# A change to a kernel

A Trainium2 kernel in raw Bass. Each change is traced through the code before it is run; then its result is given, and at the end why.

## The inputs

From the reference program:

~~~python
kernel_name = 'mk_flamingo_gated_d2_seqx_r8_2ea24b'
~~~

The reference program's inputs, by name, type and shape:

~~~text
x: float32 [32, 56, 128]
ctx_768: float32 [32, 1500, 96]
g_xattn: float32 [2]
g_ffn: float32 [2]
L0_xattn_ln1_g: float32 [128]
L0_xattn_ln1_b: float32 [128]
L0_xattn_ln2_g: float32 [96]
L0_xattn_ln2_b: float32 [96]
L0_xattn_Wq: float32 [128, 128]
L0_xattn_bq: float32 [128]
L0_xattn_Wk: float32 [96, 128]
L0_xattn_bk: float32 [128]
L0_xattn_Wv: float32 [96, 128]
L0_xattn_bv: float32 [128]
L0_xattn_Wo: float32 [128, 128]
L0_xattn_bo: float32 [128]
L0_ffn_k0: bool [256, 512]
L0_ffn_k1: bool [512, 512]
L0_ffn_k2: bool [512, 128]
L0_ffn_s0: float32 []
L0_ffn_s1: float32 []
L0_ffn_s2: float32 []
L1_xattn_Wq: float32 [128, 1024]
L1_xattn_Wk: float32 [96, 1024]
L1_xattn_Wv: float32 [96, 1024]
L1_xattn_Wo: float32 [1024, 128]
L1_xattn_bo: float32 [128]
L1_ffn_gate_kernel: float32 [128, 16]
L1_ffn_gate_bias: float32 [16]
L1_ffn_w_gate: float32 [16, 128, 64]
L1_ffn_w_up: float32 [16, 128, 64]
L1_ffn_w_down: float32 [16, 64, 128]
L1_ffn_sw_gate: float32 [128, 128]
L1_ffn_sw_up: float32 [128, 128]
L1_ffn_sw_down: float32 [128, 128]
~~~

## The kernel

This version passes the check below. Parts that the changes do not touch are left out, as marked.

~~~python
import concourse.bass as bass
from concourse import mybir
from contextlib import ExitStack
def flamingo_two_layer_kernel(nc, a, out):
    fp32, bf16, fp16, u8 = mybir.dt.float32, mybir.dt.bfloat16, mybir.dt.float16, mybir.dt.uint8
    ALU = mybir.AluOpType
    ACT = mybir.ActivationFunctionType
    AX = mybir.AxisListType
    NB, S, D = a["x"].shape
    NK, C = a["ctx_768"].shape[1:]
    C1 = C + 1
    TOK = NB * S
    G = 4
    GT = TOK // G
    GB = NB // G
    J = 12
    KP = NK // J
    H, DH = 16, 64
    HH = H // 2
    HQ = HH * S
    E0 = a["L0_xattn_Wq"].shape[1]
    MT = 112
    NT = GT // MT
    KC = NK // 3
    FF = a["L0_ffn_k1"].shape[0]
    FT = FF // 128
    NE = a["L1_ffn_w_gate"].shape[0]
    ME = a["L1_ffn_w_gate"].shape[2]
    NP = NE // 2
    EPS = 1e-05
    NGATE = 27
    MAXAT = [(0, 1), (2,), (3, 4), (5,), (6, 7), (8,), (9, 10), (11,), (), (), (), ()]
    ORDER = [NP] + list(range(NP))
    UN = 2 * J
    NATW = C1 + 1
    ctx = ExitStack()
    with ctx:
        def sb(name, shape, dt=fp32):
            return ctx.enter_context(nc.sbuf_tensor(name, shape, dt))
        def sem(name):
            return ctx.enter_context(nc.semaphore(name))
        def wait(eng, s, value):
            if not isinstance(value, int) or value > 0:
                eng.wait_ge(s, value)
        ps = ctx.enter_context(nc.psum_tensor("ps", [128, 8, 512], fp32))
        def bank16(n, dt):
            return ps[:, n, :].bitcast(dt)
        AU = sb("AU", [128, NB, 2, HQ])
        AUhi = AU[:, :, :, :].bitcast(bf16)
# ... lines 50 to 57 left out
        def carver(flat, at):
            pos = [at]
            def carve(words, dt=fp32, rows=128):
                v = flat[0:rows, pos[0]:pos[0] + words]
                pos[0] += words
                return v if dt == fp32 else v.bitcast(dt)
            return carve
        carve = carver(work[:, :], 0)
        raw = [carve(J * C, rows=KP) for _ in range(2)]
        nat_hi = [carve(J * NATW // 2, bf16, KP).rearrange("p (j c) -> p j c", j=J) for _ in range(2)]
        nat_lo = [carve(J * NATW // 2, fp16, KP).rearrange("p (j c) -> p j c", j=J) for _ in range(2)]
        T_hi = [carve(J * 64, bf16).rearrange("p (j k) -> p j k", j=J) for _ in range(2)]
        T_lo = [carve(J * 64, fp16).rearrange("p (j k) -> p j k", j=J) for _ in range(2)]
        P = [carve(HQ, rows=KP) for _ in range(4)]
# ... lines 72 to 85 left out
        SLOT = 2 * HQ
# ... lines 87 to 100 left out
        A0_hi = carve((TOK + 128) // 2, bf16)
        A0_lo = carve((TOK + 128) // 2, fp16)
# ... lines 103 to 143 left out
        mx = sb("mx", [MT, NT, 3])
        mneg = sb("mneg", [MT, NT], bf16)
        mx0 = sb("mx0", [S, 3])
        mneg0 = sb("mneg0", [128, 1], bf16)
        names = """w_in pass const prep_pe prep_ev prep_misc gates
            ln_mean ln_xc ln_sq ln_var ln_ve ln_rs ln_bc ln_xn
            x1 q0 qT a0 a0hi a0lo
            stA smA rsA x2 natA_hi natA_lo fillA fevA maxA redA negA mtA rowA qkA expA ploA pvA uA
# ... lines 152 to 156 left out
        s_rawC = [sem(f"s_rawC{n}") for n in range(2)]
# ... lines 158 to 184 left out
        NL = 16 * (len(loads) + len(loads2))
# ... lines 186 to 190 left out
            def load_a(b, k):
                wait(eng, s["natA_lo"], b - 1)
                eng.dma_start(raw[k], ctx_v[b]).then_inc(s_rawA[k], 16)
# ... lines 194 to 203 left out
            def load_c(b, k):
                wait(eng, s["natC_lo"], b - 1)
                eng.dma_start(raw[k], ctx_v[b]).then_inc(s_rawC[k], 16)
# ... lines 207 to 223 left out
        def _(eng):
# ... lines 225 to 228 left out
            for t in (idf, idb, idh):
                eng.memset(t[:, :], 0.0).then_inc(s["const"], 1)
                n += 1
            eng.memset(lower[:, :, :], 1.0).then_inc(s["const"], 1)
            eng.memset(spread[:, :], 0.0).then_inc(s["const"], 1)
            for k in range(2):
                eng.memset(nat_hi[k][:, :, C:C1], 1.0).then_inc(s["const"], 1)
                eng.memset(nat_lo[k][:, :, C:C1], 0.0).then_inc(s["const"], 1)
                eng.memset(T_hi[k], 0.0).then_inc(s["const"], 1)
                eng.memset(T_lo[k], 0.0).then_inc(s["const"], 1)
            eng.memset(mneg0[:, :], 0.0).then_inc(s["const"], 1)
            eng.memset(A0_hi[:, TOK:TOK + 128], 0.0).then_inc(s["const"], 1)
            n += 1 + 1 + 8 + 2
            eng.wait_ge(s["const"], n)
            for t in (idf, idb, idh):
                eng.affine_select(out=t[:, :], in_=t[:, :], compare_op=ALU.not_equal, fill=1.0,
                                  base=0, pattern=[[-1, 128]], channel_multiplier=1).then_inc(s["const"], 1)
            eng.affine_select(out=spread[:, :], in_=spread[:, :], compare_op=ALU.not_equal, fill=1.0,
                              base=-C, pattern=[[0, C]], channel_multiplier=1).then_inc(s["const"], 1)
            eng.affine_select(out=lower[:, :, :], in_=lower[:, :, :], compare_op=ALU.is_ge, fill=0.0,
                              base=-1, pattern=[[1, NE], [-1, NE]], channel_multiplier=0)\
               .then_inc(s["const"], 1)
            def ln_power(n):
                eng.wait_ge(s["ln_ve"], n + 1)
                eng.tensor_tensor(rstd[:, :], rstd[:, :], nhalf[0:MT, :].to_broadcast([MT, NT]), ALU.pow)\
                   .then_inc(s["ln_rs"], 1)
# ... lines 255 to 257 left out
            def rstd_a(b):
                eng.wait_ge(s["smA"], 7 * b + 7)
                eng.tensor_tensor(sm[:, 4, :], sm[:, 4, :], nhalf[0:KP, :].to_broadcast([KP, J]), ALU.pow).then_inc(s["rsA"], 1)
            def split(b, k, hi, lo):
                src = raw[k].rearrange("p (j c) -> p j c", j=J)
                eng.sem_inc(s["pass"], 1)
                eng.tensor_copy(nat_hi[k][:, :, 0:C], src).then_inc(hi, 1)
                eng.wait_ge(hi, b + 1)
                eng.tensor_tensor(nat_lo[k][:, :, 0:C], src, nat_hi[k][:, :, 0:C], ALU.subtract)\
                   .then_inc(lo, 1)
            def prep_a(b, k):
                rstd_a(b)
                eng.wait_ge(s["x2"], b + 1)
                wait(eng, s["pvA"], b - 1)
                split(b, k, s["natA_hi"], s["natA_lo"])
            prep_a(0, 0)
            prep_a(1, 1)
            with eng.Fori(1, NB // 2) as i:
# ... lines 276 to 281 left out
                   .then_inc(s["zrow"], 1)
                eng.wait_ge(s["zrow"], g + 1)
                ln_power(2 * G + 2 * g + 1)
            def prep_c(b, k):
                eng.wait_ge(s_rawC[k], 16 * (b // 2) + 16 if isinstance(b, int) else b * 8 + (16 - 8 * k))
                wait(eng, s["pvC"], UN * (b - 1))
                split(b, k, s["natC_hi"], s["natC_lo"])
            eng.wait_ge(s["pvA"], NB)
            prep_c(0, 0)
            prep_c(1, 1)
            with eng.Fori(1, NB // 2) as i:
                for k in range(2):
                    prep_c(2 * i + k, k)
            eng.wait_ge(s["pvC"], UN * NB)
            eng.memset(pairsel, 1.0).then_inc(s["sel"], 1)
            eng.wait_ge(s["sel"], 1)
# ... lines 298 to 308 left out
        def _(eng):
            for dst, src in loads2:
                eng.dma_start(dst, src).then_inc(s["w_in"], 16)
            eng.wait_ge(s["w_in"], NL)
            eng.activation(rows[:, 0:4], rows[:, 0:4], ACT.Tanh).then_inc(s["gates"], 1)
            def ln_square(n):
                eng.wait_ge(s["ln_xc"], n + 1)
                eng.activation(sqv[:, :], xc[:, :], ACT.Square).then_inc(s["ln_sq"], 1)
            with eng.Fori(0, G) as g:
# ... lines 318 to 322 left out
                eng.activation(A0_hi[0:C1, bass.ds(g * GT, GT)], ps[0:C1, 3, 0:GT], ACT.Copy)\
                   .then_inc(s["a0hi"], 1)
            def fill_evac(src_bank, q, k, sig):
                T, dt = (T_hi, bf16) if q < 2 else (T_lo, fp16)
                src = bank16(src_bank, dt)[0:C1, 0:6 * 128].rearrange("p (j k) -> p j k", j=6)
                eng.activation(T[k][0:C1, 6 * (q % 2):6 * (q % 2) + 6, 0:KP], src[:, :, 0:KP], ACT.Copy)\
                   .then_inc(sig, 1)
            def fills_a(b, k):
                for q in range(4):
                    eng.wait_ge(s["fillA"], 4 * b + q + 1)
                    fill_evac((4, 7)[q % 2], q, k, s["fevA"])
            def body_a(b, k, more):
                for u in range(2):
                    eng.wait_ge(s["qkA"], 2 * b + u + 1)
                    wait(eng, s["pvA"], b - 1)
                    slot = 2 * k + u
                    eng.activation(P[slot][:, 0:6 * S], ps[0:KP, u, 0:6 * S], ACT.Exp).then_inc(s["expA"], 1)
                if more:
                    fills_a(b + 1, 1 - k)
                eng.wait_ge(s["pvA"], b + 1)
                eng.activation(U0[:, bass.ds(b * S, S)], ps[0:C1, 3, 0:S], ACT.Copy).then_inc(s["uA"], 1)
            fills_a(0, 0)
            body_a(0, 0, True)
            body_a(1, 1, True)
            with eng.Fori(1, NB // 2 - 1) as i:
                for k in range(2):
                    body_a(2 * i + k, k, True)
            body_a(NB - 2, 0, True)
            body_a(NB - 1, 1, False)
            with eng.Fori(0, G) as g:
                eng.wait_ge(s["oB"], g + 1)
                eng.activation(qT[:, :], ps[:, 2, 0:GT], ACT.Identity, bias=bvA[:, :]).then_inc(s["oTB"], 1)
# ... lines 355 to 370 left out
            def u_evac(b, h):
                eng.wait_ge(s["pvC"], UN * b + J * (h + 1))
                eng.activation(AU[0:C1, b, h, :], ps[0:C1, 3 + h, 0:HQ], ACT.Copy).then_inc(s["uC"], 1)
            def body_c(b, k, first, last):
                for u in range(UN):
                    slot = u % 4
                    eng.wait_ge(s["qkC"], UN * b + u + 1)
                    wait(eng, s["pvC"], UN * b + u - 3)
                    eng.activation(P[slot][:, :], ps[0:KP, u % 3, 0:HQ], ACT.Exp).then_inc(s["expC"], 1)
                    if u == 2 and not first:
                        u_evac(b - 1, 1)
                    if u == J + 2:
                        u_evac(b, 0)
                    if 6 <= u < 10 and not last:
                        q = u - 6
                        eng.wait_ge(s["fillC"], 4 * (b + 1) + q + 1)
                        fill_evac(7, q, 1 - k, s["fevC"])
            for q in range(4):
                eng.wait_ge(s["fillC"], q + 1)
                fill_evac(7, q, 0, s["fevC"])
            body_c(0, 0, True, False)
# ... lines 392 to 396 left out
            with eng.Fori(0, G) as g:
# ... lines 398 to 400 left out
                eng.wait_ge(s["lg"], g + 1)
                eng.activation(gw["e1"], ps[0:MT, 6, 0:NT * NE], ACT.Exp, scale=-1.0).then_inc(s["ge"], 1)
                for i in range(NP + 1):
                    eng.wait_ge(s["gu"], (NP + 1) * g + i + 1)
# ... lines 405 to 411 left out
        def _(eng):
            eng.wait_ge(s["w_in"], NL)
            ev = [0]
            def take():
                eng.wait_ge(s["prep_pe"], ev[0] + 1)
                ev[0] += 1
                return ps[:, ev[0] % 2, :]
            for t in range(4):
                n = min(4, 14 - 4 * t)
                eng.tensor_copy(xT[:, 512 * t:512 * t + 128 * n], take()[:, 0:128 * n]).then_inc(s["prep_ev"], 1)
            eng.tensor_copy(sc[:, :], take()[:, 0:7 + NE]).then_inc(s["prep_ev"], 1)
            eng.tensor_tensor(bvA[:, :], take()[:, 0:1], bv0, ALU.add).then_inc(s["prep_ev"], 1)
            eng.tensor_scalar(wvA[:, :], wv0[:, :], cols[0:C, 2:3], None, ALU.mult).then_inc(s["prep_misc"], 1)
# ... lines 425 to 427 left out
            eng.tensor_scalar(wk0[:, :], wk0[:, :], cols[0:C, 2:3], None, ALU.mult).then_inc(s["prep_misc"], 1)
# ... lines 429 to 433 left out
                    eng.tensor_copy(dst[:, 4 * t:4 * t + 4, :], v[:, :, 0:width]).then_inc(s["prep_ev"], 1)
# ... lines 435 to 442 left out
                eng.tensor_copy(Nh[:, h0:h0 + 7:2, :], v).then_inc(s["prep_ev"], 1)
            eng.tensor_tensor(w0[:, :], k0u[:, 0, :], k0u[:, 1, :], ALU.subtract).then_inc(s["prep_misc"], 1)
            eng.tensor_scalar(w1[:, :, :], k1u, 2.0, -1.0, ALU.mult, ALU.add).then_inc(s["prep_misc"], 1)
            eng.tensor_scalar(w2[:, :, :], k2u, 2.0, -1.0, ALU.mult, ALU.add).then_inc(s["prep_misc"], 1)
            eng.wait_ge(s["prep_ev"], 5)
            eng.tensor_scalar(sx[:, 0:1], sc[:, 4:5], 4.0, None, ALU.mult).then_inc(s["prep_misc"], 1)
            eng.tensor_scalar(sx[:, 1:2], sc[:, 5:6], 2.0, None, ALU.mult).then_inc(s["prep_misc"], 1)
            eng.tensor_tensor(sx[:, 2:3], sc[:, 2:3], sc[:, 6:7], ALU.mult).then_inc(s["prep_misc"], 1)
            eng.wait_ge(s["prep_ev"], ev[0])
            eng.wait_ge(s["prep_misc"], 8)
            def layer_norm(n, src):
                eng.wait_ge(s["ln_mean"], n + 1)
                eng.tensor_tensor(xc[:, :], src, ps[:, 0, 0:GT], ALU.subtract).then_inc(s["ln_xc"], 1)
                eng.wait_ge(s["ln_var"], n + 1)
                eng.tensor_scalar(rstd[:, :], ps[0:MT, 1, 0:NT], EPS, None, ALU.add).then_inc(s["ln_ve"], 1)
                eng.wait_ge(s["ln_bc"], n + 1)
                eng.tensor_tensor(xn[:, :], xc[:, :], ps[:, 0, 0:GT], ALU.mult).then_inc(s["ln_xn"], 1)
                eng.wait_ge(s["ln_xn"], n + 1)
# ... lines 461 to 469 left out
            def stats(b, k):
                eng.wait_ge(s_rawA[k], 16 * (b // 2) + 16 if isinstance(b, int) else b * 8 + (16 - 8 * k))
                src = raw[k].rearrange("p (j c) -> p j c", j=J)
                for j in range(J):
                    eng.bn_stats(st[:, j, :], src[:, j, :]).then_inc(s["stA"], 1)
                eng.wait_ge(s["stA"], J * b + J)
                eng.tensor_tensor(sm[:, 0, :], st[:, :, 1], st[:, :, 4], ALU.add).then_inc(s["smA"], 1)
                eng.tensor_tensor(sm[:, 1, :], st[:, :, 1], st[:, :, 4], ALU.subtract).then_inc(s["smA"], 1)
                eng.tensor_tensor(sm[:, 2, :], st[:, :, 2], st[:, :, 5], ALU.add).then_inc(s["smA"], 1)
                eng.wait_ge(s["smA"], 7 * b + 3)
                eng.scalar_tensor_tensor(sm[:, 3, :], sm[:, 1, :], 0.25, sm[:, 1, :], ALU.mult, ALU.mult)\
                   .then_inc(s["smA"], 1)
                eng.tensor_scalar(sm[:, 4, :], sm[:, 2, :], 1.0 / C, EPS, ALU.mult, ALU.add)\
                   .then_inc(s["smA"], 1)
                eng.tensor_scalar(sm[:, 0, :], sm[:, 0, :], 0.5, None, ALU.mult).then_inc(s["smA"], 1)
                eng.wait_ge(s["smA"], 7 * b + 6)
                eng.tensor_tensor(sm[:, 4, :], sm[:, 4, :], sm[:, 3, :], ALU.add).then_inc(s["smA"], 1)
            def normalise(b, k):
                src = raw[k].rearrange("p (j c) -> p j c", j=J)
                eng.wait_ge(s["rsA"], b + 1)
                for j in range(J):
                    ins = eng.tensor_scalar(src[:, j, :], src[:, j, :], sm[:, 0, j:j + 1], sm[:, 4, j:j + 1],
                                            ALU.subtract, ALU.mult)
                ins.then_inc(s["x2"], 1)
            def maxima_a(b):
                for c in range(3):
                    eng.wait_ge(s["maxA"], 3 * b + c + 1)
                    eng.tensor_reduce(mx0[:, c:c + 1], ps[0:S, 5 + c % 2, 0:KC], AX.X, ALU.max)\
                       .then_inc(s["redA"], 1)
                eng.wait_ge(s["redA"], 3 * b + 3)
                wait(eng, s["mtA"], b)
                eng.tensor_reduce(mneg0[0:S, :], mx0[:, :], AX.X, ALU.max, negate=True).then_inc(s["negA"], 1)
            def row_a(b):
                eng.wait_ge(s["mtA"], b + 1)
                row = A0_hi[C:C1, bass.ds(b * S, S)]
                eng.tensor_tensor(row, bank16(2, bf16)[0:1, 0:S], row, ALU.add).then_inc(s["rowA"], 1)
            def body_a(b, k, more1, more2):
                if more2:
                    stats(b + 2, k)
                for u in range(2):
                    slot = 2 * k + u
                    eng.wait_ge(s["expA"], 2 * b + u + 1)
                    eng.tensor_tensor(P_lo[slot][:, 0:6 * S], P[slot][:, 0:6 * S],
                                      P[slot].bitcast(bf16)[:, 1:12 * S:2], ALU.subtract).then_inc(s["ploA"], 1)
                if more1:
                    maxima_a(b + 1)
                if more2:
                    normalise(b + 2, k)
                if more1:
                    row_a(b + 1)
            stats(0, 0)
            normalise(0, 0)
            stats(1, 1)
            normalise(1, 1)
            maxima_a(0)
            row_a(0)
            body_a(0, 0, True, True)
# ... lines 527 to 534 left out
            with eng.Fori(0, G) as g:
                cs = bass.ds(g * GT, GT)
                eng.wait_ge(s["bcB"], g + 1)
                eng.tensor_tensor(xc[0:C, :], U0[0:C, cs], ps[0:C, 0, 0:GT], ALU.mult).then_inc(s["unB"], 1)
                eng.wait_ge(s["ybB"], g + 1)
                eng.scalar_tensor_tensor(xT[:, cs], yb[:, :], sc[:, 0:1], xT[:, cs], ALU.mult, ALU.add)\
# ... lines 541 to 558 left out
                for h in range(H):
# ... lines 560 to 562 left out
                    eng.tensor_tensor(AUlo[0:C, bs, h // HH, HQ + at:HQ + at + S],
                                      ps[0:C, h % 4, 0:GT].rearrange("p (b q) -> p b q", b=GB),
                                      AUhi[0:C, bs, h // HH, at:at + S], ALU.subtract).then_inc(s["alo"], 1)
            def maximum(g, n):
                eng.wait_ge(s["maxC"], J * g + n + 1)
                eng.tensor_reduce(mx[:, n // 3, n % 3:n % 3 + 1], ps[0:MT, 5 + n % 2, 0:KC], AX.X, ALU.max)\
                   .then_inc(s["redC"], 1)
            def negate(g):
                eng.wait_ge(s["redC"], J * g + J)
                wait(eng, s["mtC"], g)
                eng.tensor_reduce(mneg[:, :], mx[:, :, :], AX.X, ALU.max, negate=True).then_inc(s["negC"], 1)
            def row_c(g, b, h):
                eng.wait_ge(s["mtC"], g + 1)
                eng.tensor_copy(AUhi[C:C1, b, h, 0:HQ], bank16(5, bf16)[0:1, 0:HQ]).then_inc(s["rowC"], 1)
            def body_c(b, k, last):
                for u in range(UN):
                    slot = u % 4
                    eng.wait_ge(s["expC"], UN * b + u + 1)
                    eng.tensor_tensor(P_lo[slot][:, :], P[slot][:, :], P[slot].bitcast(bf16)[:, 1:2 * HQ:2],
                                      ALU.subtract).then_inc(s["ploC"], 1)
                    h, j = u // J, u % J
                    if h == 1 and last:
                        continue
                    for n in MAXAT[j]:
                        maximum(2 * b + h + 1, n)
                    if j == 7:
                        negate(2 * b + h + 1)
                    if j == 9:
                        row_c(2 * b + h + 1, b + h, 1 - h)
            eng.wait_ge(s["zrow"], G)
            for n in range(J):
                maximum(0, n)
            negate(0)
            row_c(0, 0, 0)
            body_c(0, 0, False)
            with eng.Fori(0, NB // 2 - 1) as i:
                body_c(2 * i + 1, 1, False)
                body_c(2 * i + 2, 0, False)
            body_c(NB - 1, 1, True)
            def link(n):
                eng.wait_ge(s["gate"], n)
            eng.wait_ge(s["sumD"], 16)
            eng.reciprocal(recip[:, :], recip[:, :]).then_inc(s["recD"], 1)
            with eng.Fori(0, G) as g:
# ... lines 607 to 624 left out
                n = [0]
                def done(ins):
                    n[0] += 1
                    ins.then_inc(s["gate"], 1)
                    eng.wait_ge(s["gate"], n0 + n[0])
                te = lambda t: t.rearrange("p (t e) -> p t e", t=NT)
# ... lines 631 to 635 left out
                def ranks(v, rank, k, m):
                    v = v.rearrange("p (k m) -> p k m", k=k)
                    sh = [MT, k, m, m]
                    other = v.unsqueeze(2).to_broadcast(sh)
                    own = v.unsqueeze(3).to_broadcast(sh)
                    gt = gw["gt"][:, 0:k * m * m].rearrange("p (k e j) -> p k e j", k=k, e=m)
                    eq = gw["eq"][:, 0:k * m * m].rearrange("p (k e j) -> p k e j", k=k, e=m)
                    done(eng.tensor_tensor(gt, other, own, ALU.is_gt))
                    done(eng.tensor_tensor(eq, other, own, ALU.is_equal))
                    done(eng.tensor_tensor(eq, eq, lower[:, 0:m, 0:m].unsqueeze(1).to_broadcast(sh), ALU.mult))
                    done(eng.tensor_tensor(gt, gt, eq, ALU.add))
                    done(eng.tensor_reduce(rank.rearrange("p (k m) -> p k m", k=k), gt, AX.X, ALU.add))
# ... lines 648 to 687 left out
        def _(eng):
# ... lines 689 to 691 left out
            def give():
                n[0] += 1
                wait(eng, s["prep_ev"], n[0] - 2)
                return ps[:, n[0] % 2, :]
# ... lines 696 to 727 left out
            def layer_norm(n, src):
                eng.matmul(ps[:, 0, 0:GT], mean_w[:, :], src, start=True, stop=True).then_inc(s["ln_mean"], 1)
                eng.wait_ge(s["ln_sq"], n + 1)
                for t in range(NT):
                    mm = eng.matmul(ps[0:MT, 1, t:t + 1], sqv[:, MT * t:MT * t + MT], mean_w[:, 0:1],
                                    start=True, stop=True)
                mm.then_inc(s["ln_var"], 1)
                eng.wait_ge(s["ln_rs"], n + 1)
                for t in range(NT):
                    mm = eng.matmul(ps[:, 0, MT * t:MT * t + MT], rstd[:, t:t + 1].to_broadcast([MT, 128]),
                                    idf[0:MT, 0:MT], start=True, stop=True)
                mm.then_inc(s["ln_bc"], 1)
            with eng.Fori(0, G) as g:
                layer_norm(2 * g, xT[:, bass.ds(g * GT, GT)])
# ... lines 742 to 747 left out
                eng.wait_ge(s["a0lo"], g + 1)
            def fill(dst_bank, q, k, sig):
                src, ident, dt = (nat_hi[k], idb, bf16) if q < 2 else (nat_lo[k], idh, fp16)
                dst = bank16(dst_bank, dt)
                for i in range(6):
                    mm = eng.transpose(dst[0:C1, 128 * i:128 * i + KP], src[:, 6 * (q % 2) + i, 0:C1],
                                       ident[0:KP, 0:KP])
                mm.then_inc(sig, 1)
            def scores(dst, T, j, hi, lo, sig):
                eng.matmul(dst, T_hi[T][0:C1, j, :], hi, start=True, stop=False)
                eng.matmul(dst, T_lo[T][0:C1, j, :], hi, start=False, stop=False)
                mm = eng.matmul(dst, T_hi[T][0:C1, j, :], lo, start=False, stop=True)
                if sig is not None:
                    mm.then_inc(sig, 1)
            def values(dst, k, j, slot, c0, width, sig):
                hi = P[slot].bitcast(bf16)[:, 2 * c0 + 1:2 * (c0 + width):2]
                eng.matmul(dst, nat_hi[k][:, j, 0:C1], hi, start=(j == 0), stop=False)
                eng.matmul(dst, nat_lo[k][:, j, 0:C1], hi, start=False, stop=False)
                mm = eng.matmul(dst, nat_hi[k][:, j, 0:C1], P_lo[slot][:, c0:c0 + width], start=False,
                                stop=(j == J - 1))
                if sig is not None:
                    mm.then_inc(sig, 1)
            def fills_a(b, k):
                for q in range(4):
                    if q % 2 == 0:
                        eng.wait_ge(s["natA_hi" if q == 0 else "natA_lo"], b + 1)
                    wait(eng, s["fevA"], 4 * b + q - 1)
                    fill((4, 7)[q % 2], q, k, s["fillA"])
            def maxima_a(b, k):
                eng.wait_ge(s["fevA"], 4 * b + 2)
                for c in range(3):
                    wait(eng, s["redA"], 3 * b + max(c - 1, 0))
                    eng.matmul(ps[:, 5 + c % 2, 0:KC], A0_hi[0:C1, bass.ds(b * S, 128)],
                               T_hi[k][0:C1, 4 * c:4 * c + 4, 0:KP], start=True, stop=True).then_inc(s["maxA"], 1)
            def shift_a(b):
                eng.wait_ge(s["negA"], b + 1)
                wait(eng, s["rowA"], b)
                eng.transpose(bank16(2, bf16)[0:1, 0:128], mneg0[:, :], idb[:, :]).then_inc(s["mtA"], 1)
            def body_a(b, k, more):
                eng.wait_ge(s["rowA"], b + 1)
                eng.wait_ge(s["fevA"], 4 * b + 4)
                for u in range(2):
                    wait(eng, s["expA"], 2 * b + u - 1)
                    for i in range(6):
                        cs = bass.ds(b * S, S)
                        scores(ps[:, u, S * i:S * i + S], k, 6 * u + i, A0_hi[0:C1, cs], A0_lo[0:C1, cs],
                               s["qkA"] if i == 5 else None)
                if more:
                    fills_a(b + 1, 1 - k)
                    maxima_a(b + 1, 1 - k)
                wait(eng, s["uA"], b)
                for j in range(J):
                    if j % 6 == 0:
                        eng.wait_ge(s["ploA"], 2 * b + j // 6 + 1)
                    values(ps[0:C1, 3, 0:S], k, j, 2 * k + j // 6, S * (j % 6), S, s["pvA"] if j == J - 1 else None)
                if more:
                    shift_a(b + 1)
            eng.wait_ge(s["a0lo"], G)
            fills_a(0, 0)
            maxima_a(0, 0)
            shift_a(0)
            body_a(0, 0, True)
            body_a(1, 1, True)
# ... lines 811 to 816 left out
            with eng.Fori(0, G) as g:
# ... lines 818 to 826 left out
                for m in range(FT):
                    w = w0[:, 128 * m:128 * m + 128]
                    eng.matmul(ps[:, m, 0:GT], w, xh[:, :], start=True, stop=False)
                    eng.matmul(ps[:, m, 0:GT], w, xl[:, :], start=False, stop=True).then_inc(s["h1"], 1)
                for m in range(FT):
                    for k in range(FT):
# ... lines 833 to 837 left out
                        mm = eng.matmul(ps[:, 4 + m, 0:GT], w, hlo[:, k, :], start=False, stop=(k == FT - 1))
                    mm.then_inc(s["h2"], 1)
                for k in range(FT):
                    eng.wait_ge(s["hlo"], 2 * FT * g + FT + k + 1)
                    eng.matmul(ps[:, 0, 0:GT], w2[:, k, :], hf[:, k, :].bitcast(bf16)[:, 1:2 * GT:2],
                               start=(k == 0), stop=False)
                    mm = eng.matmul(ps[:, 0, 0:GT], w2[:, k, :], hlo[:, k, :], start=False, stop=(k == FT - 1))
                mm.then_inc(s["h3"], 1)
                eng.wait_ge(s["xB"], 2 * g + 2)
                layer_norm(2 * G + 2 * g + 1, xT[:, bass.ds(g * GT, GT)])
# ... lines 848 to 853 left out
                eng.wait_ge(s["alo"], H * g + H)
            def fill_c(b, q, k):
                if q % 2 == 0:
                    eng.wait_ge(s["natC_hi" if q == 0 else "natC_lo"], b + 1)
                wait(eng, s["fevC"], 4 * b + q)
                fill(7, q, k, s["fillC"])
            def maximum(b, h, k, n):
                g = 2 * b + h
                if n == 0:
                    wait(eng, s["rowC"], g)
                    eng.wait_ge(s["fevC"], 4 * b + 2)
                wait(eng, s["redC"], J * g + n - 1)
                t, c = n // 3, n % 3
                eng.matmul(ps[0:MT, 5 + n % 2, 0:KC], AUhi[0:C, b, h, MT * t:MT * t + MT],
                           T_hi[k][0:C, 4 * c:4 * c + 4, 0:KP], start=True, stop=True).then_inc(s["maxC"], 1)
            def shift_c(g):
                eng.wait_ge(s["negC"], g + 1)
                for t in range(NT):
                    mm = eng.transpose(bank16(5, bf16)[0:1, MT * t:MT * t + MT], mneg[:, t:t + 1],
                                       idb[0:MT, 0:MT])
                mm.then_inc(s["mtC"], 1)
            def qk(b, k, u):
                h, j = u // J, u % J
                if j == 0:
                    eng.wait_ge(s["rowC"], 2 * b + h + 1)
                    eng.wait_ge(s["fevC"], 4 * b + 4)
                wait(eng, s["expC"], UN * b + u - 2)
                scores(ps[:, u % 3, 0:HQ], k, j, AUhi[0:C1, b, h, 0:HQ], AUlo[0:C1, b, h, HQ:2 * HQ], s["qkC"])
            def body_c(b, k, last):
                for u in range(UN):
                    h, j = u // J, u % J
                    if u + 2 < UN:
                        qk(b, k, u + 2)
                    elif not last:
                        qk(b + 1, 1 - k, u + 2 - UN)
                    if h == 0 or not last:
                        for n in MAXAT[j]:
                            maximum(b + h, 1 - h, (k + h) % 2, n)
                    if j == 0:
                        wait(eng, s["uC"], 2 * b + h - 1)
                    eng.wait_ge(s["ploC"], UN * b + u + 1)
                    values(ps[0:C1, 3 + h, 0:HQ], k, j, u % 4, 0, HQ, s["pvC"])
                    if 4 <= u < 8 and not last:
                        fill_c(b + 1, u - 4, 1 - k)
                    if j == 8 and (h == 0 or not last):
                        shift_c(2 * b + h + 1)
            eng.wait_ge(s["alo"], H * G)
            for q in range(4):
                fill_c(0, q, 0)
            for n in range(J):
                maximum(0, 0, 0, n)
            shift_c(0)
            qk(0, 0, 0)
            qk(0, 0, 1)
            body_c(0, 0, False)
            with eng.Fori(0, NB // 2 - 1) as i:
                body_c(2 * i + 1, 1, False)
# ... lines 911 to 914 left out
            with eng.Fori(0, G) as g:
                def spread_row(h):
                    if h >= 2:
                        eng.wait_ge(s["unD"], H * g + h - 1)
                    at = (h % HH) * S
                    eng.matmul(ps[0:C, h % 2, 0:GT], spread[:, :],
                               AU[0:C1, bass.ds(g * GB, GB), h // HH, at:at + S], start=True, stop=True)\
                       .then_inc(s["bcD"], 1)
                spread_row(0)
                for h in range(H):
# ... lines 925 to 927 left out
                    mm = eng.matmul(ps[:, 4, 0:GT], Nh[:, h, :], un[h % 2][0:C, :], start=(h == 0), stop=(h == H - 1))
                    mm.then_inc(s["yh"], 1)
                eng.wait_ge(s["xD"], g + 1)
                layer_norm(4 * G + g, xT[:, bass.ds(g * GT, GT)])
                eng.wait_ge(s["ln_xn"], 4 * G + g + 1)
                for t in range(NT):
                    mm = eng.matmul(ps[0:MT, 6, NE * t:NE * t + NE], xn[:, MT * t:MT * t + MT], gk[:, :],
                                    start=True, stop=True)
                mm.then_inc(s["lg"], 1)
                def gate_up(i):
                    m, p = (NP + 1) * g + i, ORDER[i]
                    if i >= 2:
                        eng.wait_ge(s["moe"], m - 1)
                    wgp = wg[:, 2 * p:2 * p + 2, :].rearrange("d e m -> d (e m)") if p < NP else sg[:, :]
                    wup = wu[:, 2 * p:2 * p + 2, :].rearrange("d e m -> d (e m)") if p < NP else su[:, :]
                    eng.matmul(ps[:, 3 * (i % 2), 0:GT], wgp, xn[:, :], start=True, stop=True)
                    eng.matmul(ps[:, 3 * (i % 2) + 1, 0:GT], wup, xn[:, :], start=True, stop=True)\
                       .then_inc(s["gu"], 1)
                def weights(i):
                    eng.wait_ge(s["cTs"], g + 1)
                    eng.matmul(ps[:, 3 * (i % 2) + 2, 0:GT], pairsel[:, ORDER[i], :], combT, start=True, stop=True)\
                       .then_inc(s["cw"], 1)
# ... lines 950 to 970 left out
_INS = ['x', 'ctx_768', 'g_xattn', 'g_ffn', 'L0_xattn_ln1_g', 'L0_xattn_ln1_b', 'L0_xattn_ln2_g',
# ... lines 972 to 976 left out
_SHAPE = (32, 56, 128)
def kernel(**inputs):
# ... lines 979 to 984 left out
    for name in _INS:
# ... lines 986 to 989 left out
        args[name] = nc.dram_tensor(f"in_{name}_dram", v.shape, _mybir.dt.from_np(v.dtype),
                                    kind="ExternalInput").ap()
    out = nc.dram_tensor("out_0_dram", _SHAPE, _mybir.dt.float32, kind="ExternalOutput").ap()
# ... lines 993 to 996 left out
~~~

## The check

Each version is built for the chip and then run in the instruction-level simulator with its race detector on. The run must end, and the outputs must be finite and agree with the reference within bounds. A version can fail by a data race, a semaphore race, a deadlock, NaN or inf, wrong values, a read of memory that it has not written, or a refusal by the build. The simulator fills memory that was never written with NaN and refuses most reads of bytes that still belong to an earlier tile.

## Change 1, to the kernel above

~~~diff
--- before.py
+++ after.py
@@ -29,7 +29,11 @@
     NP = NE // 2
     EPS = 1e-05
     NGATE = 27
-    MAXAT = [(0, 1), (2,), (3, 4), (5,), (6, 7), (8,), (9, 10), (11,), (), (), (), ()]
+    FILL_AT = (4, 5, 11, 12)
+    FILL_EVAC = (7, 8, 14, 15)
+    LEAD = 3
+    ROW_AT = 8
+    AHEAD = 7
     ORDER = [NP] + list(range(NP))
     UN = 2 * J
     NATW = C1 + 1
@@ -145,7 +149,7 @@
         mneg = sb("mneg", [MT, NT], bf16)
         mx0 = sb("mx0", [S, 3])
         mneg0 = sb("mneg0", [128, 1], bf16)
-        names = """w_in pass const prep_pe prep_ev prep_misc gates
+        names = """w_in const prep_pe prep_ev prep_misc gates
             ln_mean ln_xc ln_sq ln_var ln_ve ln_rs ln_bc ln_xn
             x1 q0 qT a0 a0hi a0lo
             stA smA rsA x2 natA_hi natA_lo fillA fevA maxA redA negA mtA rowA qkA expA ploA pvA uA
@@ -258,18 +262,14 @@
             def rstd_a(b):
                 eng.wait_ge(s["smA"], 7 * b + 7)
                 eng.tensor_tensor(sm[:, 4, :], sm[:, 4, :], nhalf[0:KP, :].to_broadcast([KP, J]), ALU.pow).then_inc(s["rsA"], 1)
-            def split(b, k, hi, lo):
+            def low_part(b, k, hi, lo):
                 src = raw[k].rearrange("p (j c) -> p j c", j=J)
-                eng.sem_inc(s["pass"], 1)
-                eng.tensor_copy(nat_hi[k][:, :, 0:C], src).then_inc(hi, 1)
                 eng.wait_ge(hi, b + 1)
                 eng.tensor_tensor(nat_lo[k][:, :, 0:C], src, nat_hi[k][:, :, 0:C], ALU.subtract)\
                    .then_inc(lo, 1)
             def prep_a(b, k):
                 rstd_a(b)
-                eng.wait_ge(s["x2"], b + 1)
-                wait(eng, s["pvA"], b - 1)
-                split(b, k, s["natA_hi"], s["natA_lo"])
+                low_part(b, k, s["natA_hi"], s["natA_lo"])
             prep_a(0, 0)
             prep_a(1, 1)
             with eng.Fori(1, NB // 2) as i:
@@ -282,16 +282,11 @@
                    .then_inc(s["zrow"], 1)
                 eng.wait_ge(s["zrow"], g + 1)
                 ln_power(2 * G + 2 * g + 1)
-            def prep_c(b, k):
-                eng.wait_ge(s_rawC[k], 16 * (b // 2) + 16 if isinstance(b, int) else b * 8 + (16 - 8 * k))
-                wait(eng, s["pvC"], UN * (b - 1))
-                split(b, k, s["natC_hi"], s["natC_lo"])
-            eng.wait_ge(s["pvA"], NB)
-            prep_c(0, 0)
-            prep_c(1, 1)
+            low_part(0, 0, s["natC_hi"], s["natC_lo"])
+            low_part(1, 1, s["natC_hi"], s["natC_lo"])
             with eng.Fori(1, NB // 2) as i:
                 for k in range(2):
-                    prep_c(2 * i + k, k)
+                    low_part(2 * i + k, k, s["natC_hi"], s["natC_lo"])
             eng.wait_ge(s["pvC"], UN * NB)
             eng.memset(pairsel, 1.0).then_inc(s["sel"], 1)
             eng.wait_ge(s["sel"], 1)
@@ -327,28 +322,40 @@
                 src = bank16(src_bank, dt)[0:C1, 0:6 * 128].rearrange("p (j k) -> p j k", j=6)
                 eng.activation(T[k][0:C1, 6 * (q % 2):6 * (q % 2) + 6, 0:KP], src[:, :, 0:KP], ACT.Copy)\
                    .then_inc(sig, 1)
-            def fills_a(b, k):
-                for q in range(4):
-                    eng.wait_ge(s["fillA"], 4 * b + q + 1)
-                    fill_evac((4, 7)[q % 2], q, k, s["fevA"])
-            def body_a(b, k, more):
+            def high_part(k, sig):
+                eng.activation(nat_hi[k][:, :, 0:C], raw[k].rearrange("p (j c) -> p j c", j=J), ACT.Copy)\
+                   .then_inc(sig, 1)
+            def fill_a(b, k, q):
+                eng.wait_ge(s["fillA"], 4 * b + q + 1)
+                fill_evac((4, 7)[q % 2], q, k, s["fevA"])
+            def high_a(b, k):
+                eng.wait_ge(s["x2"], b + 1)
+                wait(eng, s["pvA"], b - 1)
+                high_part(k, s["natA_hi"])
+            def body_a(b, k, more1, more2):
                 for u in range(2):
                     eng.wait_ge(s["qkA"], 2 * b + u + 1)
                     wait(eng, s["pvA"], b - 1)
                     slot = 2 * k + u
                     eng.activation(P[slot][:, 0:6 * S], ps[0:KP, u, 0:6 * S], ACT.Exp).then_inc(s["expA"], 1)
-                if more:
-                    fills_a(b + 1, 1 - k)
+                if more1:
+                    for q in range(4):
+                        fill_a(b + 1, 1 - k, q)
                 eng.wait_ge(s["pvA"], b + 1)
                 eng.activation(U0[:, bass.ds(b * S, S)], ps[0:C1, 3, 0:S], ACT.Copy).then_inc(s["uA"], 1)
-            fills_a(0, 0)
-            body_a(0, 0, True)
-            body_a(1, 1, True)
+                if more2:
+                    high_a(b + 2, k)
+            high_a(0, 0)
+            high_a(1, 1)
+            for q in range(4):
+                fill_a(0, 0, q)
+            body_a(0, 0, True, True)
+            body_a(1, 1, True, True)
             with eng.Fori(1, NB // 2 - 1) as i:
                 for k in range(2):
-                    body_a(2 * i + k, k, True)
-            body_a(NB - 2, 0, True)
-            body_a(NB - 1, 1, False)
+                    body_a(2 * i + k, k, True, True)
+            body_a(NB - 2, 0, True, False)
+            body_a(NB - 1, 1, False, False)
             with eng.Fori(0, G) as g:
                 eng.wait_ge(s["oB"], g + 1)
                 eng.activation(qT[:, :], ps[:, 2, 0:GT], ACT.Identity, bias=bvA[:, :]).then_inc(s["oTB"], 1)
@@ -371,20 +378,28 @@
             def u_evac(b, h):
                 eng.wait_ge(s["pvC"], UN * b + J * (h + 1))
                 eng.activation(AU[0:C1, b, h, :], ps[0:C1, 3 + h, 0:HQ], ACT.Copy).then_inc(s["uC"], 1)
+            def high_c(b, k):
+                eng.wait_ge(s_rawC[k], 16 * (b // 2) + 16 if isinstance(b, int) else b * 8 + (16 - 8 * k))
+                wait(eng, s["pvC"], UN * (b - 1))
+                high_part(k, s["natC_hi"])
             def body_c(b, k, first, last):
                 for u in range(UN):
                     slot = u % 4
                     eng.wait_ge(s["qkC"], UN * b + u + 1)
                     wait(eng, s["pvC"], UN * b + u - 3)
                     eng.activation(P[slot][:, :], ps[0:KP, u % 3, 0:HQ], ACT.Exp).then_inc(s["expC"], 1)
-                    if u == 2 and not first:
+                    if u == LEAD and not first:
                         u_evac(b - 1, 1)
-                    if u == J + 2:
+                        if not last:
+                            high_c(b + 1, 1 - k)
+                    if u == J + LEAD:
                         u_evac(b, 0)
-                    if 6 <= u < 10 and not last:
-                        q = u - 6
+                    if u in FILL_EVAC and not last:
+                        q = FILL_EVAC.index(u)
                         eng.wait_ge(s["fillC"], 4 * (b + 1) + q + 1)
                         fill_evac(7, q, 1 - k, s["fevC"])
+            high_c(0, 0)
+            high_c(1, 1)
             for q in range(4):
                 eng.wait_ge(s["fillC"], q + 1)
                 fill_evac(7, q, 0, s["fevC"])
@@ -484,13 +499,15 @@
                 eng.tensor_scalar(sm[:, 0, :], sm[:, 0, :], 0.5, None, ALU.mult).then_inc(s["smA"], 1)
                 eng.wait_ge(s["smA"], 7 * b + 6)
                 eng.tensor_tensor(sm[:, 4, :], sm[:, 4, :], sm[:, 3, :], ALU.add).then_inc(s["smA"], 1)
-            def normalise(b, k):
+            def normalise(b, k, chunks):
                 src = raw[k].rearrange("p (j c) -> p j c", j=J)
-                eng.wait_ge(s["rsA"], b + 1)
-                for j in range(J):
+                if chunks[0] == 0:
+                    eng.wait_ge(s["rsA"], b + 1)
+                for j in chunks:
                     ins = eng.tensor_scalar(src[:, j, :], src[:, j, :], sm[:, 0, j:j + 1], sm[:, 4, j:j + 1],
                                             ALU.subtract, ALU.mult)
-                ins.then_inc(s["x2"], 1)
+                if chunks[-1] == J - 1:
+                    ins.then_inc(s["x2"], 1)
             def maxima_a(b):
                 for c in range(3):
                     eng.wait_ge(s["maxA"], 3 * b + c + 1)
@@ -514,13 +531,15 @@
                 if more1:
                     maxima_a(b + 1)
                 if more2:
-                    normalise(b + 2, k)
+                    normalise(b + 2, k, range(0, J // 2))
                 if more1:
                     row_a(b + 1)
+                if more2:
+                    normalise(b + 2, k, range(J // 2, J))
             stats(0, 0)
-            normalise(0, 0)
+            normalise(0, 0, range(J))
             stats(1, 1)
-            normalise(1, 1)
+            normalise(1, 1, range(J))
             maxima_a(0)
             row_a(0)
             body_a(0, 0, True, True)
@@ -563,37 +582,40 @@
                     eng.tensor_tensor(AUlo[0:C, bs, h // HH, HQ + at:HQ + at + S],
                                       ps[0:C, h % 4, 0:GT].rearrange("p (b q) -> p b q", b=GB),
                                       AUhi[0:C, bs, h // HH, at:at + S], ALU.subtract).then_inc(s["alo"], 1)
-            def maximum(g, n):
-                eng.wait_ge(s["maxC"], J * g + n + 1)
-                eng.tensor_reduce(mx[:, n // 3, n % 3:n % 3 + 1], ps[0:MT, 5 + n % 2, 0:KC], AX.X, ALU.max)\
+            def maximum(b, n):
+                t, c = n // 3 % NT, n % 3
+                if n % J == 0:
+                    wait(eng, s["negC"], 2 * b + n // J)
+                eng.wait_ge(s["maxC"], UN * b + n + 1)
+                eng.tensor_reduce(mx[:, t, c:c + 1], ps[0:MT, 5 + n % 2, 0:KC], AX.X, ALU.max)\
                    .then_inc(s["redC"], 1)
-            def negate(g):
-                eng.wait_ge(s["redC"], J * g + J)
-                wait(eng, s["mtC"], g)
-                eng.tensor_reduce(mneg[:, :], mx[:, :, :], AX.X, ALU.max, negate=True).then_inc(s["negC"], 1)
-            def row_c(g, b, h):
-                eng.wait_ge(s["mtC"], g + 1)
-                eng.tensor_copy(AUhi[C:C1, b, h, 0:HQ], bank16(5, bf16)[0:1, 0:HQ]).then_inc(s["rowC"], 1)
+                if n % J == J - 1:
+                    g = 2 * b + n // J
+                    eng.wait_ge(s["redC"], UN * b + n + 1)
+                    wait(eng, s["mtC"], g)
+                    eng.tensor_reduce(mneg[:, :], mx[:, :, :], AX.X, ALU.max, negate=True).then_inc(s["negC"], 1)
+            def row_c(b, h):
+                eng.wait_ge(s["mtC"], 2 * b + h + 1)
+                eng.tensor_copy(AUhi[C:C1, b, h, 0:HQ], bank16(7, bf16)[0:1, 0:HQ]).then_inc(s["rowC"], 1)
             def body_c(b, k, last):
                 for u in range(UN):
                     slot = u % 4
+                    if u == ROW_AT:
+                        row_c(b, 1)
+                    if u == ROW_AT + J and not last:
+                        row_c(b + 1, 0)
                     eng.wait_ge(s["expC"], UN * b + u + 1)
                     eng.tensor_tensor(P_lo[slot][:, :], P[slot][:, :], P[slot].bitcast(bf16)[:, 1:2 * HQ:2],
                                       ALU.subtract).then_inc(s["ploC"], 1)
-                    h, j = u // J, u % J
-                    if h == 1 and last:
-                        continue
-                    for n in MAXAT[j]:
-                        maximum(2 * b + h + 1, n)
-                    if j == 7:
-                        negate(2 * b + h + 1)
-                    if j == 9:
-                        row_c(2 * b + h + 1, b + h, 1 - h)
+                    if u < AHEAD:
+                        maximum(b, UN - AHEAD + u)
+                    elif not last:
+                        maximum(b + 1, u - AHEAD)
             eng.wait_ge(s["zrow"], G)
-            for n in range(J):
+            for n in range(UN - AHEAD):
                 maximum(0, n)
-            negate(0)
-            row_c(0, 0, 0)
+                if n == J - 1:
+                    row_c(0, 0)
             body_c(0, 0, False)
             with eng.Fori(0, NB // 2 - 1) as i:
                 body_c(2 * i + 1, 1, False)
@@ -767,44 +789,55 @@
                                 stop=(j == J - 1))
                 if sig is not None:
                     mm.then_inc(sig, 1)
-            def fills_a(b, k):
-                for q in range(4):
-                    if q % 2 == 0:
-                        eng.wait_ge(s["natA_hi" if q == 0 else "natA_lo"], b + 1)
-                    wait(eng, s["fevA"], 4 * b + q - 1)
-                    fill((4, 7)[q % 2], q, k, s["fillA"])
-            def maxima_a(b, k):
-                eng.wait_ge(s["fevA"], 4 * b + 2)
-                for c in range(3):
-                    wait(eng, s["redA"], 3 * b + max(c - 1, 0))
-                    eng.matmul(ps[:, 5 + c % 2, 0:KC], A0_hi[0:C1, bass.ds(b * S, 128)],
-                               T_hi[k][0:C1, 4 * c:4 * c + 4, 0:KP], start=True, stop=True).then_inc(s["maxA"], 1)
+            def fill_a(b, k, q):
+                eng.wait_ge(s["natA_hi" if q < 2 else "natA_lo"], b + 1)
+                wait(eng, s["fevA"], 4 * b + q - 1)
+                fill((4, 7)[q % 2], q, k, s["fillA"])
+            def maximum_a(b, k, c):
+                eng.wait_ge(s["fevA"], 4 * b + (1 if c == 0 else 2))
+                wait(eng, s["redA"], 3 * b + max(c - 1, 0))
+                eng.matmul(ps[:, 5 + c % 2, 0:KC], A0_hi[0:C1, bass.ds(b * S, 128)],
+                           T_hi[k][0:C1, 4 * c:4 * c + 4, 0:KP], start=True, stop=True).then_inc(s["maxA"], 1)
             def shift_a(b):
                 eng.wait_ge(s["negA"], b + 1)
                 wait(eng, s["rowA"], b)
                 eng.transpose(bank16(2, bf16)[0:1, 0:128], mneg0[:, :], idb[:, :]).then_inc(s["mtA"], 1)
+            def scores_a(b, k, u):
+                wait(eng, s["expA"], 2 * b + u - 1)
+                for i in range(6):
+                    cs = bass.ds(b * S, S)
+                    scores(ps[:, u, S * i:S * i + S], k, 6 * u + i, A0_hi[0:C1, cs], A0_lo[0:C1, cs],
+                           s["qkA"] if i == 5 else None)
+            def values_a(b, k, u):
+                if u == 0:
+                    wait(eng, s["uA"], b)
+                eng.wait_ge(s["ploA"], 2 * b + u + 1)
+                for i in range(6):
+                    values(ps[0:C1, 3, 0:S], k, 6 * u + i, 2 * k + u, S * i, S,
+                           s["pvA"] if 6 * u + i == J - 1 else None)
             def body_a(b, k, more):
                 eng.wait_ge(s["rowA"], b + 1)
                 eng.wait_ge(s["fevA"], 4 * b + 4)
-                for u in range(2):
-                    wait(eng, s["expA"], 2 * b + u - 1)
-                    for i in range(6):
-                        cs = bass.ds(b * S, S)
-                        scores(ps[:, u, S * i:S * i + S], k, 6 * u + i, A0_hi[0:C1, cs], A0_lo[0:C1, cs],
-                               s["qkA"] if i == 5 else None)
+                scores_a(b, k, 0)
+                scores_a(b, k, 1)
                 if more:
-                    fills_a(b + 1, 1 - k)
-                    maxima_a(b + 1, 1 - k)
-                wait(eng, s["uA"], b)
-                for j in range(J):
-                    if j % 6 == 0:
-                        eng.wait_ge(s["ploA"], 2 * b + j // 6 + 1)
-                    values(ps[0:C1, 3, 0:S], k, j, 2 * k + j // 6, S * (j % 6), S, s["pvA"] if j == J - 1 else None)
+                    fill_a(b + 1, 1 - k, 0)
+                    fill_a(b + 1, 1 - k, 1)
+                values_a(b, k, 0)
                 if more:
+                    maximum_a(b + 1, 1 - k, 0)
+                    maximum_a(b + 1, 1 - k, 1)
+                values_a(b, k, 1)
+                if more:
+                    maximum_a(b + 1, 1 - k, 2)
+                    fill_a(b + 1, 1 - k, 2)
+                    fill_a(b + 1, 1 - k, 3)
                     shift_a(b + 1)
             eng.wait_ge(s["a0lo"], G)
-            fills_a(0, 0)
-            maxima_a(0, 0)
+            for q in range(4):
+                fill_a(0, 0, q)
+            for c in range(3):
+                maximum_a(0, 0, c)
             shift_a(0)
             body_a(0, 0, True)
             body_a(1, 1, True)
@@ -857,19 +890,19 @@
                     eng.wait_ge(s["natC_hi" if q == 0 else "natC_lo"], b + 1)
                 wait(eng, s["fevC"], 4 * b + q)
                 fill(7, q, k, s["fillC"])
-            def maximum(b, h, k, n):
-                g = 2 * b + h
+            def maximum(b, k, n):
+                h, t, c = n // J, n // 3 % NT, n % 3
                 if n == 0:
-                    wait(eng, s["rowC"], g)
                     eng.wait_ge(s["fevC"], 4 * b + 2)
-                wait(eng, s["redC"], J * g + n - 1)
-                t, c = n // 3, n % 3
+                wait(eng, s["redC"], UN * b + n - 1)
                 eng.matmul(ps[0:MT, 5 + n % 2, 0:KC], AUhi[0:C, b, h, MT * t:MT * t + MT],
                            T_hi[k][0:C, 4 * c:4 * c + 4, 0:KP], start=True, stop=True).then_inc(s["maxC"], 1)
-            def shift_c(g):
+            def shift_c(b, h, filled):
+                g = 2 * b + h
                 eng.wait_ge(s["negC"], g + 1)
+                eng.wait_ge(s["fevC"], filled)
                 for t in range(NT):
-                    mm = eng.transpose(bank16(5, bf16)[0:1, MT * t:MT * t + MT], mneg[:, t:t + 1],
+                    mm = eng.transpose(bank16(7, bf16)[0:1, MT * t:MT * t + MT], mneg[:, t:t + 1],
                                        idb[0:MT, 0:MT])
                 mm.then_inc(s["mtC"], 1)
             def qk(b, k, u):
@@ -882,29 +915,33 @@
             def body_c(b, k, last):
                 for u in range(UN):
                     h, j = u // J, u % J
-                    if u + 2 < UN:
-                        qk(b, k, u + 2)
+                    if u + LEAD < UN:
+                        qk(b, k, u + LEAD)
                     elif not last:
-                        qk(b + 1, 1 - k, u + 2 - UN)
-                    if h == 0 or not last:
-                        for n in MAXAT[j]:
-                            maximum(b + h, 1 - h, (k + h) % 2, n)
+                        qk(b + 1, 1 - k, u + LEAD - UN)
+                    if u < AHEAD:
+                        maximum(b, k, UN - AHEAD + u)
+                    elif not last:
+                        maximum(b + 1, 1 - k, u - AHEAD)
                     if j == 0:
                         wait(eng, s["uC"], 2 * b + h - 1)
                     eng.wait_ge(s["ploC"], UN * b + u + 1)
                     values(ps[0:C1, 3 + h, 0:HQ], k, j, u % 4, 0, HQ, s["pvC"])
-                    if 4 <= u < 8 and not last:
-                        fill_c(b + 1, u - 4, 1 - k)
-                    if j == 8 and (h == 0 or not last):
-                        shift_c(2 * b + h + 1)
+                    if u in FILL_AT and not last:
+                        fill_c(b + 1, FILL_AT.index(u), 1 - k)
+                    if u == ROW_AT - 1:
+                        shift_c(b, 1, 4 * b + (4 if last else 6))
+                    if u == ROW_AT + J - 1 and not last:
+                        shift_c(b + 1, 0, 4 * b + 8)
             eng.wait_ge(s["alo"], H * G)
             for q in range(4):
                 fill_c(0, q, 0)
-            for n in range(J):
-                maximum(0, 0, 0, n)
-            shift_c(0)
-            qk(0, 0, 0)
-            qk(0, 0, 1)
+            for n in range(UN - AHEAD):
+                maximum(0, 0, n)
+                if n == J - 1:
+                    shift_c(0, 0, 4)
+            for u in range(LEAD):
+                qk(0, 0, u)
             body_c(0, 0, False)
             with eng.Fori(0, NB // 2 - 1) as i:
                 body_c(2 * i + 1, 1, False)
~~~

### Trace

1. Hunks in order.
- Constants: `MAXAT` goes; `FILL_AT`, `FILL_EVAC`, `LEAD = 3`, `ROW_AT = 8`, `AHEAD = 7` come. Semaphore `pass` is dropped.
- GpSimd: `split` becomes `low_part` (only `nat_lo`); its waits on `x2`, `pvA`, `s_rawC`, `pvC` go.
- ScalarE: `high_part`, `high_a`, `high_c` write `nat_hi`; fill evacuations and `u_evac` move to new values of `u`.
- VectorE: `normalise` runs in two halves around `row_a`; phase C maxima are renumbered 0..23 per batch; `row_c` reads bank 7 instead of 5.
- TensorE: phase A values and fills interleave; phase C scores lead by three, and the shift writes bank 7.

2. Sizes: S=56, TOK=1792, GT=448, HQ=448, MT=112, NT=4, UN=24. Four tiles times three chunks give 12 maxima per half, so n=0..23 gives `n // 3 % NT` in 0..3. Nothing is allocated.

3. Who writes `nat_hi` in phase A? `high_a(b, k)` waits for `x2` b+1 and `pvA` b-1. For b=2 it follows `eng.wait_ge(s["pvA"], 1)` in body 0, so batch 0's readers of slot 0 are finished. `low_part` waits for `natA_hi` b+1, which carries both removed waits to the `nat_lo` write. `load_a` waits for `natA_lo` b-1, which follows the ScalarE read of `raw`. The ones column `C:C1` is disjoint from the copied `0:C`. ScalarE may read fp32 SBUF and write bf16 SBUF, so the operands are legal.

4. Can split `normalise` mix statistics? `rsA` is awaited in the first half; `sm` is next written by `stats` in the following body, behind both halves in a queue the Trainium skill's PSUM page calls strict FIFO. `x2` rises once, at chunk 11. `row_a` touches only the row and bank 2.

5. Does phase A circle? In body b, TensorE's fills 0 and 1 of b+1 need `natA_hi` b+2, raised at the end of ScalarE body b-1 (batches 0 and 1 beforehand). That needs `x2` b+2, behind `row_a(b)`, which needs TensorE's `shift_a(b)` at the end of body b-1. All are earlier. ScalarE's fill evacuations 2 and 3 need fills issued after `values_a(b, k, 1)`; those values need only both exponentials, already issued. Fill 2 needs `fevA` 4(b+1)+1, already reachable, and `natA_lo` b+2, which GpSimd gives without waiting on body b. At the start, `high_a(0,0)` and `high_a(1,1)` need `x2` 1 and 2, which VectorE gives before `maxima_a(0)`; GpSimd gets `natA_hi` 1 before its `rstd_a(1)`. The last calls pass `more2=False` for NB-2 and NB-1. No cycle.

6. Phase A operands: `maximum_a` c=0 reads T columns 0..3 after `fevA` 4b+1 (columns 0..5); c=1 and c=2 wait for 4b+2. Banks 0/1 hold scores, 3 values, 4/7 fills, 5/6 maxima. The open group in bank 3 shares no zero region with them, since `start` clears only its own bank.

7. Entering phase C: was the lost `pvA` NB wait needed? ScalarE waits for `pvA` b+1 in `body_a(NB - 1, ...)` before `high_c(0, 0)`, and `low_part` follows `natC_hi`. Part of the carve layout is left out, so its overlaps cannot be checked here; the new writes stand no earlier in their dependencies than ScalarE's printed phase B loop.

8. `high_c(b+1)` at u=3 of body b waits for `pvC` 24b, so values of b-1, the last users of slot 1-k, are complete. Raw thresholds: batch 2i+2 gives 16i+32 at k=0, and batch 2i+3 also 16i+32 at k=1. Both agree with `16 * (b // 2) + 16`. Batches 0 and 1 are converted beforehand; bodies 1..NB-2 do 2..NB-1.

9. Lead of three over three score banks: `qk(u)` waits for `expC` 24b+u-2, thus exp u-3, the last reader of that bank. At body u=0, `qk(3)` needs exp 0, whose score was issued in the lead-in. Next batch's u=0 needs 24b+22, that is exp 21 on bank 0. P slot u%4 is guarded by `pvC` 24b+u-3.

10. Fill timing: fill 0 at TensorE u=4, fill 1 at u=5 needs `fevC` 4b+5, raised at ScalarE u=7. Exp 7 needs score 7, issued at TensorE u=4, and `pvC` 24b+4. Available. At u=7, maximum n=0 of b+1 needs `fevC` 4b+6, raised after exp 8; score 8 went out at u=5 and values 4 are done. Fill 3 at u=12 needs evacuation 2 at ScalarE u=14; score 14 was issued at u=11, values 10 done. At ScalarE u=15, `u_evac(b, 0)` needs 24b+12, met by values 11. No cycle.

11. Is bank 7 now contended between fills and the row? `shift_c(b, 1, 4 * b + 6)` at u=7 waits until evacuations 0 and 1 finish. VectorE reads at its u=8. Fill 2 at u=11 has no direct `rowC` wait, yet `qk` for score 12, issued at u=9, has `eng.wait_ge(s["rowC"], 2 * b + h + 1)`, value 2b+2. That closes it. The second shift at u=19 waits for 4b+8; `row_c(b + 1, 0)` at u=20 is awaited by score 0 at u=21, before the next fill at u=4. In the last body no fills occur and `fevC` stops at 4b+4, exactly the value used. In the lead-in `filled` is 4.

12. Maxima chain: lead-in n=0..16, bodies n=17..23 then next n=0..16, alike on both engines. TensorE waits for `redC` 24b+n-1, releasing the same-parity bank; at n=0 that is the prior n=22. Bank 5 no longer holds the row, so the old `rowC` wait is unneeded. n=11 is reduced at u=18 before the u=19 shift; n=23 at u=6 before u=7. Negation waits for `mtC` g, protecting `mneg`; `mx` reuse waits for `negC` 2b or 2b+1. VectorE at u=8 blocks on `mtC` 2b+2; that shift needs values up to 7, whose low parts VectorE has already issued.

13. Overwrites: T slot 1-k is rewritten at ScalarE u=7, after `fillC`, behind every b-1 score and maximum in TensorE order. `u_evac(b, 1)` rewrites AU only after batch b's values, past all maxima of b. Bank 4 reuse at u=12 waits for `uC` 2b; ScalarE raises it at u=3.

14. Forecast: nothing found fails. The riskiest new access is bank 7 shared by fills and shifted row, closed by the `rowC` wait in `qk` and the `fevC` wait in `shift_c`. The remaining doubt is the omitted layout. The version is expected to pass.

Verdict before the run: it passes the check (chance of passing: 88 in 100).

### Result

The version passed the check.

## Why change 1 passed

A near version failed with a data race:

~~~text
RaceCondition: Single-core race (core 0)
WRITE(mx) without proper synchronization with prior op READ(mx) which is DVE instruction #1453, but this WRITE is only synchronized with DVE instructions through #1452.
Prior Instruction I-2246 : DVE TensorReduce wait:S[s_mtC]>=1 out=[dt.bfloat16@mneg_set:[[4, 112], [1, 4]]] in=[dt.float32@mx_set:[[12, 112], [3, 4], [1, 3]]] op=AluOpType.max axis=AxisListType.X negate=True  update:S[s_negC]++1
Current Instruction I-2250 : DVE TensorReduce wait:S[s_maxC]>=25 out=[dt.float32@mx_set:[[12, 112], [1, 1]]] in=[dt.float32@ps_set+2560:[[4096, 112], [1, 500]]] op=AluOpType.max axis=AxisListType.X  update:S[s_redC]++1
~~~

From that version to this one:

~~~diff
--- before.py
+++ after.py
@@ -585,4 +585,6 @@
             def maximum(b, n):
                 t, c = n // 3 % NT, n % 3
+                if n % J == 0:
+                    wait(eng, s["negC"], 2 * b + n // J)
                 eng.wait_ge(s["maxC"], UN * b + n + 1)
                 eng.tensor_reduce(mx[:, t, c:c + 1], ps[0:MT, 5 + n % 2, 0:KC], AX.X, ALU.max)\
~~~

It could most easily have broken in `mx`. VectorE's `maximum` now runs once per `u` with no idle steps between rounds (24 a batch, as before), so the negation that reads all of `mx` (n=23, at u=6) is followed at u=7 by n=0 of the next batch, which writes `mx[:, 0, 0:1]`. The next `row_c`, whose `mtC` wait would imply the negation had finished, comes only at u=8. The added `if n % J == 0: wait(eng, s["negC"], 2 * b + n // J)` orders them: at b=1, n=0 it waits for `negC` 2.

The near version lacks exactly those lines. Its message names the pair: I-2246, the negation waiting `s_mtC>=1` (b=0, n=23), and I-2250, the write waiting `s_maxC>=25` (b=1, n=0). The `maxC` wait shows a TensorE matmul finished, not that the negation has read `mx`. The message supplies the rule: the write must be synchronized with the prior DVE read, through #1453 rather than #1452. Same-queue order does not satisfy it. The Vector engine page measures read-after-write, not this write-after-read, so harm on a chip is unclear and was not run.

In the earlier kernel `negate` stood at j=7 and `row_c` at j=9, so the `mtC` wait came before the next `maximum`.

The trace in hindsight. The forecast was right. Step 12 decided it: "`mx` reuse waits for `negC` 2b or 2b+1", which recounts as n=0 and n=12. No step's conclusion is false, but step 5 says the phase A values "need only both exponentials", and `values_a` also waits for `ploA` and `uA`; both can be reached, so no cycle follows. Step 14 ranked shared bank 7 as the riskiest access, while the near version broke at `mx`; the bank 7 waits do hold as step 11 counts them. Step 4 leaned on queue order for `sm`; the printed `eng.wait_ge(s["stA"], J * b + J)` also stands between `normalise` and the next `sm` write. Step 7 left the omitted carve layout open; the pass settles that for the simulator only.

To carry over. When a reduction loop is renumbered so that a buffer's next write directly follows its last read on VectorE, find the wait between them: here a cross-engine wait (`mtC` in `row_c`) had protected `mx` and came too late after the move.
